# A change to a kernel

A Trainium2 kernel in raw Bass. Each change is traced through the code before it is run; then its result is given, and at the end why.

## The inputs

From the reference program:

~~~python
kernel_name = 'mk_perceiver_d1_seqx_r2_6412f3'
~~~

The reference program's inputs, by name, type and shape:

~~~text
x: float32 [1, 512, 1024]
ctx_512: float32 [1, 8192, 256]
L0_xattn_Wq: float32 [1024, 1024]
L0_xattn_Wkv_expand: float32 [2048, 256]
L0_xattn_Wout: float32 [1024, 1024]
L0_attn_w_gate: float32 [5632, 1024]
L0_attn_norm_gate: float32 [1024]
L0_attn_w_down: float32 [1024, 2816]
L0_attn_norm_down: float32 [2816]
L0_ffn_rms_weight: float32 [1024]
L0_ffn_router_w: float32 [1024, 8]
L0_ffn_w_gate: float32 [8, 1024, 512]
L0_ffn_w_up: float32 [8, 1024, 512]
L0_ffn_w_down: float32 [8, 512, 1024]
L0_ffn_sw_gate: float32 [1024, 512]
L0_ffn_sw_up: float32 [1024, 512]
L0_ffn_sw_down: float32 [512, 1024]
~~~

## The kernel

This version passes the check below. Parts that the changes do not touch are left out, as marked.

~~~python
from contextlib import ExitStack
import concourse.bass as bass
from concourse import mybir
P = 128
TOK, DM, LAT = 512, 1024, 256
NT = TOK // P
KD = DM // P
KL = LAT // P
NH, HD = 16, 64
NPAIR = NH // 2
FB, KB = 2816, 22
GC, GW = 11, 256
NE, FE, KE = 8, 512, 4
NGRP = NE + 1
RAW = 2048
NABS = 2 * GC + GC
# ... lines 17 to 20 left out
XT_TILES = MAXT + 2
HEAD = ((0, 0), (0, 1), (0, 2), (1, 0), (1, 1), (1, 2), (0, 3), (1, 3))
BLK0 = NS - 1
GATHER = (XT_TILES - BLK0) * R
DRAM_TILES = MAXT + NT + 2
NZERO = (XT_TILES - NS) * R // (P // 2)
TB = (0, 1)
TB_FIRST = (2, 5)
GBK = (0, 1, 3, 4)
AB = (2, 5)
# ... lines 31 to 43 stand in the diff
AORD = (9, 10)
RORD = (0, 2, 1, 3, 4, 5, 6, 7, 8, 9, 10)
HTB = ((2, 3, 2), (2, 3, 2), (2, 3, 4), (5, 4, 2))
HTW = ((None, None, 1), (3, 2, 4), (6, 5, None), (None, 9, 7))
DB = ((0, 1), (6, 7), (0, 1), (2, 3))
MAGIC = 12582912.0
RSQRT0 = 1597463007
HBLK = [(3, 0), (2, 512), (0, 896), (1, 1024)]
SOFF = dict(HBLK)
TBLK = [(0, 0), (1, 512), (3, 896), (2, 1024)]
TOFF = dict(TBLK)
STRIP = 1280
# ... lines 56 to 58 left out
ALU, ACT, AX = mybir.AluOpType, mybir.ActivationFunctionType, mybir.AxisListType
def program(nc, x, ctxT, wv, wqk, wo, wbit, n_gate, n_down, n_rms, wrt, wmoe, out, rows_dram):
    es = ExitStack()
    with es:
# ... lines 63 to 67 left out
        class Region:
            def __init__(self, at):
                self.at = at
            def __call__(self, name, shape, dt):
# ... lines 72 to 74 left out
                t = nc.alloc_sbuf_tensor_at(name, shape, dt, offset=self.at)
# ... lines 76 to 85 left out
        ONEF = keep("ONEF", [P, P], f32)
# ... lines 87 to 90 left out
        ACCW = keep("ACCW", [P, NABS], f32)
# ... lines 92 to 94 left out
        RT = keep("RT", [P, 512], f32)
# ... lines 96 to 105 left out
        WS = RT[:, 24:26]
# ... lines 107 to 126 left out
        OTH = a("OTH", [P, KD, TOK], f32r)
        OTL = a("OTL", [P, KD, TOK], f32r)
# ... lines 129 to 139 left out
        PR = [a(f"PR{h}", [P, STRIP], f32) for h in range(2)]
        RA = [a(f"RA{j}", [P, RAW], f32) for j in range(5)]
        CTX = nc.alloc_sbuf_tensor_at("CTX", [P, KL, TOK], f32, offset=V.manual_sbuf_range[0])
        WVH = nc.alloc_sbuf_tensor_at("WVH", [P, KL, DM], f32r, offset=OTH.manual_sbuf_range[0])
        WVL = nc.alloc_sbuf_tensor_at("WVL", [P, KL, DM], f32r, offset=OTL.manual_sbuf_range[0])
        XN = [nc.alloc_sbuf_tensor_at(f"XN{t}", [P, DM], f32, offset=T.manual_sbuf_range[0])
              for t, T in enumerate((PR[0], PR[1], QH, KH))]
        w = [Region(T.manual_sbuf_range[0]) for T in (XTH, XTL, V, CTH, WQH)]
        WOH = [w[m](f"WOH{m}", [P, 2, DM], f32r) for m in range(4)]
# ... lines 149 to 154 stand in the diff
            return Region(start + offset)(name, shape, dt)
        b = Region(start)
        TD1 = b("TD1", [P, 16, DM], bf16)
        TX = [nc.alloc_sbuf_tensor_at(f"TX{c}", [P, KD, 2 * GW], bf16, offset=T.manual_sbuf_range[0])
              for c, T in ((2, WOL[1]), (3, WOH[1]))]
        def gate_buffer(c):
            return TG[c % 4] if c % 4 < 2 else TX[c % 4 - 2]
        HQ = b("HQ", [P, FB], bf16)
        b.at = start + 38912
# ... lines 164 to 170 left out
        RD = b("RD", [P, RAW], f32)
        SG = [b(f"SG{t}", [P, GW], f32) for t in range(2)]
        assert b.at == RA[1].manual_sbuf_range[0]
# ... lines 174 to 178 left out
        JUNK = at("JUNK", [P, RAW], bf16, 83968)
# ... lines 180 to 182 left out
        WH[1:] = [c(f"WH{m}", [P, RAW * 2], f32r) for m in (1, 2)]
# ... lines 184 to 186 left out
        XT = nc.alloc_sbuf_tensor_at("XT", [P, KD, TAIL_R], f32, offset=HTH.manual_sbuf_range[0] + 4 * KE * 2 * R)
        assert c.at == HB.manual_sbuf_range[0]
        WH[0] = c("WH0", [P, RAW * 2], f32r)
        WL[0] = c("WL0", [P, RAW * 2], f32r)
        EX = c("EX", [P, KD, 2, R], f32r)
        UT = c("UT", [P, 3, R], f32)
        XT0 = nc.alloc_sbuf_tensor_at("XT0", [P, KD, TAIL_R], f32, offset=UT.manual_sbuf_range[0])
        XH0 = nc.alloc_sbuf_tensor_at("XH0", [P, KD, P], f32r, offset=HTH.manual_sbuf_range[0])
        HX = nc.alloc_sbuf_tensor_at("HX", [P, KE, 2 * R], f32r, offset=HTH.manual_sbuf_range[0])
        assert c.at <= TG[0].manual_sbuf_range[0]
        c.at = TG[0].manual_sbuf_range[0]
        WL[1:] = [c(f"WL{m}", [P, RAW * 2], f32r) for m in (1, 2)]
        HT1H = c("HT1H", [P, KE, P], f32r)
        HT1L = c("HT1L", [P, KE, P], f32r)
        RC = RB + [c(f"RC{j}", [P, RAW], f32) for j in (4, 5)]
        H3 = c("H3", [P, NT, DM], f32)
        assert c.at == RA[1].manual_sbuf_range[0]
        HE = Region(a.at)("HE", [P, FE], f32)
        SR = Region(a.at)("SR", [P, KE, R], f32)
        kept = Region(H3.manual_sbuf_range[0])
# ... lines 207 to 212 left out
        RB16 = [RB[j][:, :].bitcast(i16)[:, 0:RAW] for j in range(4)]
        RD2 = nc.alloc_sbuf_tensor_at("RD2", [P, RAW], f32, offset=HQT[0].manual_sbuf_range[0])
        RIN = {i: nc.alloc_sbuf_tensor_at(f"RIN{i}", [P, RAW], f32, offset=T.manual_sbuf_range[0] + at)
# ... lines 216 to 218 left out
        r = Region(TG[0].manual_sbuf_range[0])
        NR = r("NR", [P, DM], f32)
        H3T = [r(f"H3T{t}", [P, KD, P], f32) for t in range(2)]
        H3T += [nc.alloc_sbuf_tensor_at(f"H3T{t}", [P, KD, P], f32, offset=T.manual_sbuf_range[0])
                for t, T in ((2, HT1H), (3, HTH))]
        g = Region(RC[0].manual_sbuf_range[0])
# ... lines 225 to 229 left out
        bank = [BK[i // 3][:, i % 3 * 512:i % 3 * 512 + 512] if i < 6 else BK[i - 4][:, :] for i in range(8)]
        S = {}
        def s(name):
            if name not in S:
                S[name] = sem(name)
            return S[name]
        for n in ("const", "v_eps", "sqrt", "ln",
                  "x_in0", "x_in1", "x_in2", "x_in3", "ctx_in", "ctx_in2", "norm_in",
                  "xn", "xn_a", "wq_pe", "xt_pe", "xt_hi", "xt_lo", "ct_hi", "ct_lo", "wv_hi", "wv_lo", "v_pe", "v_ev", "wv_in",
                  "wq_hi", "wq_a", "q_pe", "k_pe", "q_hi", "q_lo", "k_hi", "k_lo", "vp_hi", "vp_lo", "s_pe",
                  "nmax", "exp", "rsum", "pn", "t_pe", "pt_hi", "pt_lo", "av_pe", "ot_hi", "ot_lo",
                  "nd_in", "nr_in", "gscale", "raw_d", "raw_8", "rnd_d", "ternd", "hst", "hmx", "wo_hi", "wo_d", "wo_p", "x2",
                  "y_tile", "hnd", "wsum", "wsum_pe", "wscale", "zq", "zt_pe", "xq",
# ... lines 243 to 249 left out
        free_a = [sem(f"free_a{j}") for j in range(5)]
        in_x = [sem(f"raw_x{j}") for j in range(2)]
        sum_x = [sem(f"sum_x{j}") for j in range(2)]
# ... lines 253 to 280 left out
        def col(k):
            return SM[:, 4 * k:4 * k + 4]
        def inv_sqrt(e, v, q, dst, sync_value):
# ... lines 284 to 289 left out
            o(e.tensor_scalar(t, t, -0.5, 1.5, ALU.mult, ALU.add))
# ... lines 291 to 305 left out
        def root(e, v, q):
            roots[0] += 1
            e.wait_ge(s("v_eps"), roots[0])
            e.activation(q, v, ACT.Sqrt).then_inc(s("sqrt"), 1)
# ... lines 310 to 317 left out
        def row_scale(e):
            e.tensor_scalar(col(2), MV[:, :, 1:2].rearrange("p a b -> p (a b)"), 1e-5, None, ALU.add)\
# ... lines 320 to 324 left out
        def tile_stats(e, t, eps):
# ... lines 326 to 332 left out
            o(e.tensor_scalar(col(2)[:, one], MV[:, t, 1:2], 1e-5, eps, ALU.add, ALU.mult))
            o(e.tensor_tensor(col(2)[:, one], col(2)[:, one], MV[:, t, 1:2], ALU.add))
        @blk.sync
        def _(e):
# ... lines 337 to 343 left out
            e.dma_start(RX[1][:, 0:STRIP], wqk[0]).then_inc(in_x[1], 16)
            def qk_load(c):
                e.wait_ge(free_a[0], c + 1)
                src = wqk[c] if isinstance(c, int) else wqk[bass.ds(c, 1), :, :].rearrange("a p n -> p (a n)")
                e.dma_start(RA[0][:, 0:STRIP], src).then_inc(in_a[0], 16)
            def sum_load(j, chunk, uses):
                if uses is not None:
                    e.wait_ge(free_a[j], uses)
                src = wbit[chunk] if isinstance(chunk, int) else \
                    wbit[bass.ds(chunk, 1), :, :].rearrange("a p n -> p (a n)")
                e.dma_start(RA[j][:, :], src).then_inc(in_a[j], 16)
            def wo_load(m):
                e.dma_start(RA[WO_SLOTS[m]][:, :], wo[m]).then_inc(in_a[WO_SLOTS[m]], 16)
            for n in range(4):
                sum_load(1 + n, 4 + n, None)
            e.dma_start(RX[0][:, :], wbit[8]).then_inc(in_x[0], 16)
            qk_load(1)
            e.dma_start(RX[1][:, :], wbit[9]).then_inc(in_x[1], 16)
            for j in (1, 2, 3):
                sum_load(j, 11 + j, 1)
            sum_load(4, 10, 1)
            e.dma_start(WR[:, :, :], wrt).then_inc(s("norm_in"), 16)
            def pair_loads(c):
# ... lines 367 to 396 stand in the diff
            def down_load(i, name):
                e.dma_start(down_raw(i)[:, :], wbit[2 * GC + i]).then_inc(s(name) if isinstance(name, str) else name, 16)
            e.wait_ge(s("wo_d"), 2)
            for n in range(4):
                bit_load(n, 4 + n, "tern", 1 + n)
            down_load(1, "raw_d")
            e.wait_ge(s("y_tile"), NT)
            e.dma_start(ND[:, :], n_down.partition_broadcast(P)).then_inc(s("nd_in"), 16)
            for n in range(4):
                bit_load(n, 8 + n, "tern_a", 1 + n)
            down_load(0, in_x[0])
            down_load(2, in_x[1])
# ... lines 409 to 411 left out
            down_load(3, "raw_e")
# ... lines 413 to 417 left out
            for n in range(2):
                bit_load(2 + n, 2 * GC + 6 + n, "tern", 15 + n)
            for n in range(2):
                bit_load(n, 2 * GC + 4 + n, "tern", 17 + n)
            e.wait_ge(s("ternd"), DORD.index(1) + 1)
            down_load(9, "raw_d")
            bit_load(0, 2 * GC + 10, "ternd", DORD.index(4) + 1)
            e.wait_ge(s("h"), 8 + 4 * GC)
            e.dma_start(NR[:, :], n_rms.partition_broadcast(P)).then_inc(s("nr_in"), 16)
            def group_loads(gi, first):
                for j in (1, 2, 3, 0, 4, 5) if first else range(6):
                    if first and j == 0:
                        e.wait_ge(s("tern_a"), AORD.index(10) + 5)
                    elif first and j < 4:
                        e.wait_ge(s("ternd"), DORD.index((10, 5, 6, 7)[j]) + 1)
# ... lines 433 to 468 left out
            with e.Fori(1, NE) as gi:
                group_loads(gi + 1, False)
                n, t0 = group_of(e, gi)
                with e.Fori(0, n) as i:
# ... lines 473 to 477 left out
            with e.Fori(0, n) as i:
# ... lines 479 to 491 left out
        def _(e):
            for ins in (e.memset(IDF[:, :], 0.0), e.memset(IDB[:, :], 0.0), e.memset(MASK[:, :], 0.0),
                        e.memset(TRI[:, :], 1.0), e.memset(ONEB[:, :], 1.0), e.memset(ONEF[:, :], 1.0),
# ... lines 495 to 511 left out
            def w_split(c, second=False):
                for q, at in enumerate((slice(0, WQA * P), slice(WQA * P, STRIP))):
# ... lines 514 to 517 left out
                    e.wait_ge(s(("wq_pe" if second else "k_pe", "q_pe")[q]), c)
                    hi, lo = (T[:, :, :].rearrange("p a b -> p (a b)")[:, at] for T in (WQH, WQL))
                    e.tensor_tensor(hi.rearrange("p (a b) -> p a b", b=P), RA[0][:, at].rearrange("p (a b) -> p a b", b=P),
                                    ONEF[:, :].rearrange("p (a b) -> p a b", a=1).to_broadcast([P, (WQA, STRIP // P - WQA)[q], P]),
                                    ALU.mult).then_inc(s("wq_hi"), 1)
                    e.wait_ge(s("wq_hi"), c * 2 + q + 1)
                    e.tensor_tensor(lo, RA[0][:, at], hi.bitcast(f32), ALU.subtract)\
                        .then_inc((s("wq_a"), free_a[0])[q], 1)
# ... lines 526 to 532 left out
            e.tensor_tensor(WVL[:, 1, 0:512], RA[0][:, DM:DM + 512], WVH[:, 1, 0:512].bitcast(f32),
                            ALU.subtract).then_inc(free_a[0], 1)
            for q, at in enumerate((slice(0, WQA * P), slice(WQA * P, STRIP))):
                if q == 0:
                    e.wait_ge(s("xn"), 3)
                e.wait_ge(s("wq_hi"), q + 1)
                hi, lo = (T[:, :, :].rearrange("p a b -> p (a b)")[:, at] for T in (WQH, WQL))
                e.tensor_tensor(lo, RX[1][:, at], hi.bitcast(f32), ALU.subtract).then_inc((s("wq_a"), free_a[0])[q], 1)
            w_split(1, True)
            v_lo(0)
            with e.Fori(2, NPAIR) as c:
                w_split(c)
                v_lo(c - 1)
            def wo_lo(m):
# ... lines 547 to 556 stand in the diff
                e.tensor_tensor(HB[:, t, cs], HB[:, t, cs], ND[:, cs], ALU.mult).then_inc(s("hnd"), 1)
            e.wait_ge(s("nd_in"), 16)
            for t in range(NT):
                norm_down(t, t, 0, 2 * GW)
            with e.Fori(1, 4) as it:
                for t in range(NT):
                    norm_down(t, it * 4 + t, it * (2 * GW), 2 * GW)
            own["pool"] = Own(e, "pself")
            def newton(n):
                o = own["pool"]
# ... lines 567 to 569 left out
                for step in range(3):
                    o(e.tensor_tensor(a, y, y, ALU.mult))
                    o(e.tensor_tensor(b, a, xh, ALU.mult))
                    o(e.tensor_tensor(b, b, CST[:, 0:2], ALU.add))
# ... lines 574 to 598 left out
            with e.Fori(2, NE + 1) as gi:
                waits(e, ("m_hi", gi * 6 + 6))
                at = slice(RAW, 2 * RAW)
# ... lines 602 to 611 left out
        def _(e):
            own["dve"] = o = Own(e, "dself")
            e.sem_inc(s("ot_lo"), 1)
# ... lines 615 to 626 left out
            def row_norm(t):
                e.wait_ge(s("ln"), 1)
                e.tensor_scalar(XN[t][:, :], XRES[:, t, :], col(0)[:, t:t + 1], col(1)[:, t:t + 1], ALU.mult, ALU.add)\
# ... lines 630 to 652 left out
            def absum_x(j, column):
                e.wait_ge(in_x[j], 16 + 16 * j)
                e.tensor_reduce(ACCW[:, column:column + 1], RX[j][:, :], AX.X, ALU.add, apply_absolute_value=True)\
                    .then_inc(sum_x[j], 1)
            def absum(j, column, n):
                e.wait_ge(in_a[j], n)
                e.tensor_reduce(ACCW[:, column], RA[j][:, :], AX.X, ALU.add, apply_absolute_value=True)\
                    .then_inc(free_a[j], 1)
# ... lines 661 to 667 left out
            def row_maxima(c):
                for h in range(2):
                    for n, (i, off) in enumerate(HBLK):
                        if h == 0 and n != 2:
                            e.wait_ge(s("s_pe"), c * 3 + (1, 2, 0, 3)[n])
                        ins = e.tensor_reduce(NM[:, h, i:i + 1], STR[h][:, off:off + P * (i + 1)], AX.X, ALU.max,
# ... lines 674 to 676 left out
            def normalise(c):
                for h in range(2):
# ... lines 679 to 681 left out
                    for n, (i, off) in enumerate(HBLK):
                        v = PR[h][:, off:off + P * (i + 1)]
# ... lines 684 to 691 left out
            def out_lo(c):
                at = bass.ds(c, 1)
                e.wait_ge(s("ot_hi"), c + 1)
                e.tensor_tensor(OTL[:, at, :].rearrange("p a n -> p (a n)"), bank[7],
                                OTH[:, at, :].rearrange("p a n -> p (a n)").bitcast(f32), ALU.subtract)\
                    .then_inc(s("ot_lo"), 1)
            def wo_lo(m):
                e.wait_ge(s("wo_hi"), WO_ORDER.index(m) + 1)
                e.tensor_tensor(WOL[m][:, :, :], r3(RA[WO_SLOTS[m]][:, :], 2), WOH[m][:, :, :].bitcast(f32),
                                ALU.subtract).then_inc(s("wo_d"), 1)
            def pair(c, more):
# ... lines 703 to 707 left out
                if more:
                    absum(2, bass.ds(c * 3 + 10, 1), c * 16 + 16)
                else:
                    wo_lo(0)
                out_lo(c - 1)
            absum(2, slice(5, 6), 16)
            k_split(0)
            absum(4, slice(7, 8), 16)
            q_split(0)
            absum_x(1, 9)
            with e.Fori(1, NPAIR - 1) as c:
                pair(c, True)
            pair(NPAIR - 1, False)
            row_maxima(NPAIR - 1)
            normalise(NPAIR - 1)
# ... lines 723 to 729 stand in the diff
                o(e.tensor_scalar(MC[:, 1:2], bank[7][:, 1:2], 1.0 / (FB * DM), 1e-5, ALU.mult, ALU.max))
                e.reciprocal(SW[:, :], MC[:, :]).then_inc(s("wscale"), 1)
            def gate_rows(t):
                one = slice(t, t + 1)
                e.wait_ge(s("y_tile"), t + 1)
                for q in range(2):
                    v = XRES[:, t, q * 512:q * 512 + 512]
                    ins = e.tensor_tensor(v, bank[YB[t][q]], v, ALU.add)
                ins.then_inc(s("x2"), 1)
                e.wait_ge(s("x2"), t + 1)
                tile_stats(e, t, 1e-8)
# ... lines 741 to 749 stand in the diff
                o(e.tensor_scalar(col(8)[:, one], col(8)[:, one], col(5)[:, one], 127.0, ALU.mult, ALU.mult))
                if t >= 2:
                    e.wait_ge(s("zt_pe"), t - 1)
                o(e.tensor_scalar(ZQ[t % 2][:, :].bitcast(i16), zt[:, :], col(8)[:, one], None, ALU.mult))
                e.tensor_copy(ZQ[t % 2][:, :], ZQ[t % 2][:, :].bitcast(i16)).then_inc(s("zq"), 1)
# ... lines 755 to 768 stand in the diff
                e.tensor_scalar(dst, RB16[j], 1.0, -1.0, ALU.min, ALU.max).then_inc(s("tern"), 1)
            def gate_weights(c):
                dst = gate_buffer(c)
                for q in range(2):
                    ternary(dst[:, 4 * q:4 * q + 4, :].rearrange("p a b -> p (a b)"), 2 * (c % 2) + q, 2 * c + q)
            def down_rows(i):
                T, k = (TD2, 2 * i - 16) if isinstance(i, int) and i >= 8 else (TD1, 2 * i)
                return T[:, bass.ds(k, 2), :].rearrange("p a b -> p (a b)")
            def down_clamp(i):
                raw = down_raw(i)[:, :].bitcast(i16)[:, 0:RAW]
                e.wait_ge(s("rnd_d"), RORD.index(i) + 1)
# ... lines 780 to 790 left out
            def unit_max(u, at, width, t0=0, t1=NT):
                waits(e, ("hnd", u * 4 + t1))
                e.tensor_reduce(AMAX[:, bass.ds(u, 1), t0:t1].rearrange("p a b -> p (a b)"),
                                HB[:, t0:t1, bass.ds(at, width)], AX.X, ALU.max, apply_absolute_value=True)\
# ... lines 795 to 837 left out
            def last_maximum(unit, t0, at, width, normed):
                e.wait_ge(s("hnd"), normed)
                e.tensor_reduce(AMAX[:, unit, t0:t0 + 2], HB[:, t0:t0 + 2, at:at + width], AX.X, ALU.max,
                                apply_absolute_value=True).then_inc(s("hmx"), 1)
            def hidden_root(t0, stats, units):
# ... lines 843 to 850 left out
                o(e.scalar_tensor_tensor(out=x, in0=var, scalar=1e-8, in1=x, op0=ALU.add, op1=ALU.add))
                o(e.tensor_scalar(SEED[:, two], x.bitcast(i32), 1, None, ALU.logical_shift_right))
                o(e.tensor_scalar(y.bitcast(i32), SEED[:, two], -1.0, float(RSQRT0), ALU.mult, ALU.add))
                e.tensor_scalar(x, x, -0.5, None, ALU.mult).then_inc(s("hst"), 1)
            def hidden_scale(t0, maxima, units):
# ... lines 856 to 858 left out
                for t in range(t0, t0 + 2):
                    ins = e.tensor_reduce(col(11)[:, t:t + 1], AMAX[:, 0:units, t:t + 1].rearrange("p a b -> p (a b)"),
                                          AX.X, ALU.max)
# ... lines 862 to 877 left out
            def second_residual(t):
                for q in range(2):
                    v = XRES[:, t, q * 512:q * 512 + 512]
                    e.wait_ge(s("d_pe"), 2 * t + q + 1)
                    ins = e.scalar_tensor_tensor(out=v, in0=bank[DB[t][q]], scalar=col(8)[:, t:t + 1], in1=v,
                                                 op0=ALU.mult, op1=ALU.add)
# ... lines 884 to 886 left out
            def split(gi, m, qs=(0, 1)):
                for q in qs:
                    j = 2 * m + q
                    e.wait_ge(s("m_hi"), gi * 6 + (M_FIRST[j] if isinstance(gi, int) and gi == 1 else j) + 1)
                    e.tensor_tensor(WL[m][:, q * RAW:q * RAW + RAW], RC[j][:, :],
                                    WH[m][:, q * RAW:q * RAW + RAW].bitcast(f32), ALU.subtract)\
# ... lines 893 to 904 left out
            def first_rows_lo():
                e.wait_ge(s("et_hi"), NS * 3 + 1)
                e.tensor_tensor(EX[:, :, 1, P:R], XT0[:, :, :], EX[:, :, 0, P:R].bitcast(f32), ALU.subtract)
                for q in range(2):
                    ks = slice(4 * q, 4 * q + 4)
                    e.wait_ge(s("x_in1"), 17 + q)
                    e.tensor_tensor(EX[:, ks, 1, 0:P], r3(bank[TB_FIRST[q]], 4), XH0[:, ks, :].bitcast(f32),
                                    ALU.subtract).then_inc(s("et_lo"), 1)
            def routed_lo(t, at=TB):
                for q in range(2):
                    ks = slice(4 * q, 4 * q + 4)
                    e.wait_ge(s("et_hi"), t * 3 + q + 1)
                    ins = e.tensor_tensor(EX[:, ks, 1, 0:P], r3(bank[at[q]], 4), EX[:, ks, 0, 0:P].bitcast(f32), ALU.subtract)
# ... lines 918 to 922 left out
            def gate_sum(t, q):
                waits(e, ("gate_a", t * 3 + q + 1))
                v = SR[:, 2 * q:2 * q + 2, :]
                e.tensor_tensor(v, routed_columns(2 * q, 2, 0), v, ALU.add).then_inc(s("hsum"), 1)
            def routed_product(t):
                waits(e, ("gate_a", t * 3 + 3))
                for n, (f, m) in enumerate(((0, 2), (2, 1), (3, 1))):
# ... lines 930 to 934 left out
                    ins = e.tensor_tensor(v, u, v, ALU.add)
# ... lines 936 to 939 left out
            def routed_hidden_lo(t, q):
                ks = slice(2 * q, 2 * q + 2)
                e.wait_ge(s("ht_hi"), t * 2 + q + 1)
                e.tensor_tensor(HX[:, ks, R:R + TAIL_R], SR[:, ks, P:R], HX[:, ks, P:R].bitcast(f32), ALU.subtract)
                e.tensor_tensor(HX[:, ks, R + TAIL_R:2 * R], SR[:, ks, 0:P], HX[:, ks, 0:P].bitcast(f32), ALU.subtract)\
# ... lines 945 to 964 left out
            def shared_result(t, n, at=2):
                waits(e, ("y2_pe", n + 2))
                for q in range(2):
                    v = XRES[:, t, q * 512:q * 512 + 512]
                    ins = e.tensor_tensor(v, bank[at + q], v, ALU.add)
                ins.then_inc(s("ys_d"), 1)
            def result(t):
# ... lines 972 to 974 left out
                for q in range(2):
                    v = XY[YTAIL, q * 512:q * 512 + 512]
                    ins = e.tensor_tensor(v, bank[6 + q][YTAIL, :], v, ALU.add)
                ins.then_inc(s("ys_d"), 1)
            def router_rows(t):
# ... lines 980 to 983 left out
                o(e.scalar_tensor_tensor(out=H3[:, t, :], in0=XRES[:, t, :], scalar=col(1)[:, one], in1=NR[:, :],
                                         op0=ALU.add, op1=ALU.mult))
# ... lines 986 to 1005 left out
            for ks in HGRP:
                hidden_integers(1, *ks)
# ... lines 1008 to 1021 left out
            for ks in HGRP:
                hidden_integers(2, *ks)
# ... lines 1024 to 1063 left out
            e.tensor_tensor(MSB[:, :, :], M0B[:, 0, :, :], M0B[:, 1, :, :], ALU.add).then_inc(s("slots_m"), 1)
# ... lines 1065 to 1071 left out
            o(e.tensor_scalar(CTF[:, 1:9], NEF[:, :], float(R), 1.0, ALU.is_gt, ALU.add))
            for k in (2, 3):
                o(e.scalar_tensor_tensor(out=CTF[:, 1:9], in0=NEF[:, :], scalar=float(k * R), in1=CTF[:, 1:9],
                                         op0=ALU.is_gt, op1=ALU.add))
            for k in range(1, NE):
                o(e.tensor_tensor(CTF[:, 11 + k:12 + k], CTF[:, 10 + k:11 + k], CTF[:, k:k + 1], ALU.add))
            o(e.tensor_tensor(CTF[:, 31:32], CTF[:, 18:19], CTF[:, 8:9], ALU.add))
            e.tensor_copy(CNT[:, :], CTF[0:1, :]).then_inc(s("cnt"), 1)
            for t in range(NT):
                ins = e.scalar_tensor_tensor(out=AT[:, t, :], in0=CTF[:, 11:19], scalar=float(R),
                                             in1=POS[:, 8 * t:8 * t + 8], op0=ALU.mult, op1=ALU.add)
# ... lines 1083 to 1086 left out
            o(e.tensor_reduce(SLF[:, :], SLM[:, :, :, :].rearrange("p k t e -> p (k t) e"), AX.X, ALU.add))
            e.tensor_scalar(SLOT[:, :, :].rearrange("p a b -> p (a b)"), SLF[:, :], float(-BLK0 * R), None, ALU.add)\
# ... lines 1089 to 1091 left out
            o(e.tensor_scalar(WT[:, 2, :], WT[:, 1, :], 1.0, None, ALU.add))
# ... lines 1093 to 1120 left out
            with e.Fori(1, NE) as gi:
                n, t0 = group_of(e, gi)
                with e.Fori(0, n) as i:
# ... lines 1124 to 1126 left out
            with e.Fori(0, n) as i:
# ... lines 1128 to 1134 left out
            def routed(t, name="fin"):
                v = XRES[:, t, :]
                e.wait_ge(s(f"fin_in{t}"), 16)
                o(e.scalar_tensor_tensor(out=v, in0=GA[:, t, :], scalar=WT[:, 0, t:t + 1], in1=v,
                                         op0=ALU.mult, op1=ALU.add))
                e.wait_ge(s(f"fin_b{t}"), 16)
                e.scalar_tensor_tensor(out=v, in0=GB[:, t, :], scalar=WT[:, 1, t:t + 1], in1=v,
                                       op0=ALU.mult, op1=ALU.add).then_inc(s(name), 1)
# ... lines 1143 to 1149 left out
            for q in range(2):
                v = XRES[:, 2, q * 512:q * 512 + 512]
                ins = e.tensor_tensor(v, bank[4 + q], v, ALU.add)
# ... lines 1153 to 1156 left out
            for q in range(2):
# ... lines 1158 to 1160 left out
                e.tensor_tensor(v, bank[2 + q], v, ALU.add).then_inc(s("fin"), 1)
        @blk.scalar
        def _(e):
# ... lines 1164 to 1194 left out
            root(e, col(2), col(3))
            for q, at in enumerate((slice(0, WQA * P), slice(WQA * P, STRIP))):
                if q == 0:
                    e.wait_ge(in_x[1], 16)
# ... lines 1199 to 1207 left out
            def absum(j, column, n):
                e.wait_ge(in_a[j], n)
                e.activation(RA[j][:, :], RA[j][:, :], ACT.Abs, accum_out=ACCW[:, column]).then_inc(free_a[j], 1)
            def absum_kept(j, chunk, n, last):
                if last:
                    e.wait_ge(*last)
                e.wait_ge(in_a[j], n)
                e.activation(JUNK[:, :], RA[j][:, :], ACT.Abs, accum_out=ACCW[:, chunk:chunk + 1])\
                    .then_inc(free_a[j], 1)
# ... lines 1217 to 1219 left out
            def q_split(c):
                e.wait_ge(s("q_pe"), c + 1)
# ... lines 1222 to 1225 left out
            def exponentials(c):
                for h in range(2):
                    for n, (i, off) in enumerate(HBLK):
                        if n != 2:
                            e.wait_ge(s("nmax"), c * 6 + 3 * h + (1, 2, 0, 3)[n])
                        ins = e.activation(PR[h][:, off:off + P * (i + 1)], STR[h][:, off:off + P * (i + 1)],
                                           ACT.Exp, bias=NM[:, h, i:i + 1], accum_out=RS[:, h, i:i + 1])
                    ins.then_inc(s("exp"), 1)
            def probs_hi(c):
                for h in range(2):
                    e.wait_ge(s("t_pe"), c * 2 + h + 1)
                    e.activation(PTH[h][:, :], STR[h][:, 0:STRIP], ACT.Copy).then_inc(s("pt_hi"), 1)
            def out_hi(c):
                e.wait_ge(s("av_pe"), c + 1)
                e.activation(OTH[:, bass.ds(c, 1), :].rearrange("p a n -> p (a n)"), bank[7], ACT.Copy)\
# ... lines 1241 to 1244 left out
            absum(1, slice(4, 5), 16)
            absum(3, slice(6, 7), 16)
            q_split(0)
            e.wait_ge(in_x[0], 16)
            e.activation(RX[0][:, :], RX[0][:, :], ACT.Abs, accum_out=ACCW[:, 8:9]).then_inc(sum_x[0], 1)
            e.wait_ge(s("v_ev"), 2 * NT)
            values_hi(0)
            e.preload_act_table(ACT.Exp)
            def wo_hi(m):
                j = WO_SLOTS[m]
                e.wait_ge(in_a[j], 16 * WO_IN[m])
                e.activation(WOH[m][:, :, :], r3(RA[j][:, :], 2), ACT.Copy).then_inc(s("wo_hi"), 1)
            def pair(c, more):
                exponentials(c - 1)
                k_split(c)
                probs_hi(c - 1)
# ... lines 1261 to 1291 stand in the diff
                    .then_inc(s("xq"), 1)
            def rounded(j, use):
                if not isinstance(use, int) or use:
                    e.wait_ge(in_b[j], use * 16)
# ... lines 1296 to 1302 stand in the diff
                e.activation(raw[:, :].bitcast(i16)[:, 0:RAW], raw[:, :], ACT.Copy, scale=SW[:, 1:2])\
                    .then_inc(s("rnd_d"), 1)
            def down_sign(i):
                raw = down_raw(i)[:, :].bitcast(i16)[:, 0:RAW]
# ... lines 1307 to 1321 stand in the diff
            rounded(0, 1)
            rounded(1, 1)
            rows_out(1)
            root(e, col(2)[:, 2:3], col(3)[:, 2:3])
            rounded(2, 1)
            rounded(3, 1)
            rows_out(2)
            e.wait_ge(s("y_tile"), NT)
            sign(2, 0)
            root(e, col(2)[:, 3:4], col(3)[:, 3:4])
# ... lines 1332 to 1336 left out
            def head_block(n):
# ... lines 1338 to 1343 left out
                if c:
                    e.wait_ge(s("h"), 9 + HEAD.index((0, t)))
# ... lines 1346 to 1349 left out
            rounded(0, 2)
            head_block(7)
            rounded(1, 2)
# ... lines 1353 to 1357 left out
            def group(c):
# ... lines 1359 to 1361 left out
                rounded(j, use)
                gate_block(c, 2)
                gate_block(c, 3)
                rounded(j + 1, use)
# ... lines 1366 to 1388 left out
            def split(gi, t0, ms=(0, 1, 2), qs=(0, 1)):
                for m in ms:
                    if t0 is not None:
                        e.wait_ge(s(("gate_pe", "up_pe", "y2_pe")[m]), t0 + 1 if m == 2 else t0 * (2, 4)[m])
                    for q in qs:
                        e.wait_ge(in_c[2 * m + q], gi * 16 + 16)
                        e.activation(WH[m][:, q * RAW:q * RAW + RAW], RC[2 * m + q][:, :], ACT.Copy)\
                            .then_inc(s("m_hi"), 1)
            def router_root(t):
                root(e, col(2)[:, t:t + 1], col(3)[:, t:t + 1])
# ... lines 1399 to 1409 left out
            e.wait_ge(s("rnd_d"), RORD.index(3) + 1)
# ... lines 1411 to 1413 left out
            e.wait_ge(s("ternd"), DORD.index(3) + 1)
# ... lines 1415 to 1479 left out
            def tile(t):
# ... lines 1481 to 1485 left out
                for q in range(2):
                    ks = slice(2 * q, 2 * q + 2)
                    waits(e, ("hsum", t * 5 + q + 1))
                    ins = e.activation(SR[:, ks, :], SR[:, ks, :], ACT.Silu)
                ins.then_inc(s("gate_a"), 1)
                for q in range(2):
                    ks = slice(2 * q, 2 * q + 2)
                    e.wait_ge(s("eh"), t * 2 + q + 1)
                    e.activation(HX[:, ks, 0:R], SR[:, ks, :], ACT.Copy).then_inc(s("ht_hi"), 1)
# ... lines 1495 to 1507 left out
            with e.Fori(1, NE) as gi:
                n, t0 = group_of(e, gi)
                with e.Fori(0, n) as i:
# ... lines 1511 to 1513 left out
            with e.Fori(0, n) as i:
# ... lines 1515 to 1523 left out
        def _(e):
# ... lines 1525 to 1554 left out
            e.wait_ge(free_a[0], 1)
# ... lines 1556 to 1561 left out
            def part(ks, hi, lo, at):
                return [(WQH[:, at + k, :], WQL[:, at + k, :], hi[:, k, :], lo[:, k, :]) for k in ks]
            def project_first(c):
# ... lines 1565 to 1572 left out
                e.wait_ge(s("ot_lo"), c)
                three(e, bank[7], part(range(KL), CTH, CTL, 4), True, True).then_inc(s("k_pe"), 1)
            def project_rest(c):
                e.wait_ge(free_a[0], c + 2)
                three(e, bank[6], part(range(4, KD), XTH, XTL, KL), False, True).then_inc(s("q_pe"), 1)
            def scores(c):
# ... lines 1579 to 1581 left out
                                 skip_group_check=True)
                e.wait_ge(s("q_lo"), c + 1)
                e.wait_ge(s("k_lo"), c + 1)
                for i, off in HBLK:
                    w = P * (i + 1)
                    q = slice(i * P, i * P + P)
                    for j, (a, b) in enumerate(((QH, KH), (QH, KLo), (QL, KH))):
                        for h in range(2):
                            rows = slice(HD * h, HD * h + HD)
                            m = e.matmul(STR[h][:, off:off + w], a[rows, q], b[rows, 0:w], start=False, stop=j == 2,
# ... lines 1592 to 1599 stand in the diff
                        for j in range(i + 1):
                            at = TOFF[j] + (i - j) * P
                            m = e.transpose(STR[h][:, at:at + P], PR[h][:, off + j * P:off + j * P + P], IDF[:, :])
                    m.then_inc(s("t_pe"), 1)
            def attend(c, more):
                if more:
                    e.wait_ge(s("k_lo"), c + 2)
                e.wait_ge(s("vp_lo"), c + 1)
                for n, (V1, P1, h) in enumerate(((VH, PTH, 0), (VL, PTH, 0), (VH, PTH, 1), (VL, PTH, 1),
                                                 (VH, PTL, 0), (VH, PTL, 1))):
# ... lines 1610 to 1624 left out
            with e.Fori(1, NPAIR) as c:
# ... lines 1626 to 1629 left out
                scores(c)
            def wout(t, q, ks, first, last):
                cs = slice(q * 512, q * 512 + 512)
                return three(e, bank[YB[t][q]],
                             [(OTH[:, k, t * P:t * P + P], OTL[:, k, t * P:t * P + P],
                               WOH[k // 2][:, k % 2, cs], WOL[k // 2][:, k % 2, cs]) for k in ks], first, last)
            def rows_t(t):
                e.wait_ge(s("zq"), t + 1)
                for k in range(KD):
                    m = e.transpose(bank[ZB[t]].bitcast(bf16)[:, k * P:k * P + P], ZQ[t % 2][:, k * P:k * P + P],
# ... lines 1640 to 1667 stand in the diff
                    m = e.matmul(bank[out], XQ[:, k, t * P:t * P + P], weights[:, k, :],
                                 start=k == 0, stop=k == KD - 1)
                m.then_inc(s("g_pe"), 1)
            def gate_group(c, p, weights, name, n):
                e.wait_ge(s(name), n)
                for t in range(NT):
                    e.wait_ge(s("h"), 4 * c + t + 1)
                    gate_block(weights, 4 * p + t, t)
            for n, (c, t) in enumerate(HEAD):
# ... lines 1677 to 1683 left out
            for c in (2, 3):
                e.wait_ge(s("tern_a"), 2 * c - 2)
                for t in range(NT):
                    e.wait_ge(s("h"), 9 + HEAD.index((c - 2, t)))
# ... lines 1688 to 1712 left out
            def down_ready(i):
                if i in AORD:
                    e.wait_ge(s("ternd"), DORD.index(8) + 1)
                    e.wait_ge(s("tern_a"), AORD.index(i) + 5)
                else:
                    e.wait_ge(s("ternd"), DORD.index(i) + 1)
            e.wait_ge(s("h"), 8 + 32 + LAST.index((8, 3)) + 1)
# ... lines 1720 to 1730 left out
            for q in range(2):
                e.wait_ge(s("h"), 8 + 32 + LAST.index((9, 2 + q)) + 1)
# ... lines 1733 to 1752 left out
            for g, ks in enumerate(HGRP):
                e.wait_ge(s("hqt"), 7 + g)
                down_part(2, 0, *ks)
# ... lines 1756 to 1803 left out
            def high_weights(m, row, ks, first, last):
                for k in ks:
                    ins = e.matmul(bank[m], EX[:, k, row, 0:P], WH[m][:, k * FE:k * FE + FE],
                                   start=first and k == ks[0], stop=last and k == ks[-1])
                return ins
            def low_weights(m, ks, last):
                for k in ks:
                    ins = e.matmul(bank[m], EX[:, k, 0, 0:P], WL[m][:, k * FE:k * FE + FE],
                                   start=False, stop=last and k == ks[-1])
# ... lines 1813 to 2002 left out
            with e.Fori(0, tiles_first[0]) as i:
                routed_tile(i + NS, 1)
            with e.Fori(2, NE) as gi:
                n, t0 = group_of(e, gi)
                with e.Fori(0, n) as i:
                    routed_tile(t0 + i, gi)
            n, t0 = group_of(e, NE)
            with e.Fori(0, n) as i:
# ... lines 2011 to 2013 left out
def kernel(**inputs):
# ... lines 2015 to 2021 left out
    def halves(a):
        n, p, w = a.shape
        return a.reshape(n, p, w // RAW, RAW).transpose(0, 2, 1, 3).reshape(-1, p, RAW)
    wkv = g["L0_xattn_Wkv_expand"]
    wq_c = chunks(g["L0_xattn_Wq"].T, P).reshape(NPAIR, P, KD * P)
    wk_c = chunks(wkv[:DM].T, P).reshape(NPAIR, P, KL * P)
    wg = g["L0_attn_w_gate"]
    gate_up = np.concatenate([wg[:FB].T.reshape(DM, GC, 1, GW), wg[FB:].T.reshape(DM, GC, 1, GW)], axis=2)
    gate_c = halves(chunks(gate_up.reshape(DM, 2 * FB), 2 * GW).reshape(GC, P, KD * 2 * GW))
    down_c = g["L0_attn_w_down"].T.reshape(GC, 2, P, DM).transpose(0, 2, 1, 3).reshape(GC, P, RAW)
    def expert(wgate, wup, wdown):
        def rows(a, k):
            return a.reshape(k, P, -1).transpose(1, 0, 2).reshape(1, P, 2 * RAW)
# ... lines 2035 to 2038 left out
    arrays = {
        "x": g["x"][0],
        "ctxT": g["ctx_512"][0, :TOK].T.reshape(KL, P, TOK).transpose(1, 0, 2),
        "wv": wkv[DM:].T.reshape(KL, P, DM).transpose(1, 0, 2).reshape(P, RAW),
        "wqk": np.concatenate([wq_c[:, :, :4 * P], wk_c, wq_c[:, :, 4 * P:]], axis=2),
        "wo": g["L0_xattn_Wout"].T.reshape(4, 2, P, DM).transpose(0, 2, 1, 3).reshape(4, P, RAW),
        "wbit": np.concatenate([gate_c, down_c], axis=0),
# ... lines 2046 to 2058 left out
~~~

## The check

Each version is built for the chip and then run in the instruction-level simulator with its race detector on. The run must end, and the outputs must be finite and agree with the reference within bounds. A version can fail by a data race, a semaphore race, a deadlock, NaN or inf, wrong values, a read of memory that it has not written, or a refusal by the build. The simulator fills memory that was never written with NaN and refuses most reads of bytes that still belong to an earlier tile.

## Change 1, to the kernel above

~~~diff
--- before.py
+++ after.py
@@ -31,13 +31,13 @@
 HB3 = ((4, 5), (6, 1), (4, 5), (6, 1))
 VB = ((6, 7, 0, 1), (2, 3, 4, 5))
 WO_SLOTS = (4, 3, 0, 2)
-WO_IN = (6, 8, 9, 8)
+WO_IN = (4, 8, 9, 8)
 YB = ((6, 0), (1, 2), (4, 5), (3, 7))
 ZB = (0, 1, 4, 3)
 WQA = 6
 WARM = 20
 HGRP = ((0, 8), (8, 16), (16, 22))
-WO_ORDER = (0, 1, 3, 2)
+WO_ORDER = (3, 0, 1, 2)
 M_FIRST = (2, 3, 4, 5, 0, 1)
 LAST = ((8, 0), (8, 1), (9, 0), (9, 1), (10, 0), (10, 1), (8, 2), (8, 3), (9, 2), (9, 3), (10, 2), (10, 3))
 DORD = (0, 2, 1, 3, 4, 5, 6, 7, 8)
@@ -149,6 +149,7 @@
         WOL = [w[m + m // 3](f"WOL{m}", [P, 2, DM], f32r) for m in range(4)]
         last = Region(a.at)
         ZERO = last("ZERO", [P, DM // 2], f32)
+        RP = nc.alloc_sbuf_tensor_at("RP", [P, RAW], f32, offset=PR[0].manual_sbuf_range[0])
         RX = [nc.alloc_sbuf_tensor_at(f"RX{j}", [P, RAW], f32, offset=T[0].manual_sbuf_range[0])
               for j, T in enumerate((PTH, PTL))]
         def at(name, shape, dt, offset):
@@ -367,30 +368,34 @@
                 qk_load(c)
                 for j in (1, 2, 3):
                     sum_load(j, c * 3 + 8 + j, c)
-            for c in (2, 3, 4):
-                pair_loads(c)
-                sum_load(4, (11, 31, 32)[c - 2], c)
-            with e.Fori(5, NPAIR - 1) as c:
+            pair_loads(2)
+            sum_load(4, 11, 2)
+            with e.Fori(3, NPAIR - 1) as c:
                 pair_loads(c)
             qk_load(NPAIR - 1)
-            e.wait_ge(free_a[4], 5)
+            e.wait_ge(free_a[4], 3)
             wo_load(0)
-            sum_load(1, 30, NPAIR - 1)
+            e.wait_ge(free_a[2], NPAIR - 1)
+            wo_load(3)
             e.wait_ge(free_a[3], NPAIR - 1)
             wo_load(1)
-            e.wait_ge(free_a[2], NPAIR - 1)
-            wo_load(3)
             e.wait_ge(free_a[0], NPAIR + 1)
             wo_load(2)
-            sum_load(1, 0, NPAIR)
+            sum_load(1, 0, NPAIR - 1)
             e.wait_ge(s("wo_d"), 1)
             sum_load(4, 3, None)
             e.wait_ge(s("wo_p"), 1)
+            sum_load(2, 1, None)
+            e.wait_ge(s("wo_p"), 2)
             sum_load(3, 2, None)
-            e.wait_ge(s("wo_p"), 2)
-            sum_load(2, 1, None)
+            e.wait_ge(s("t_pe"), 2 * NPAIR)
+            e.dma_start(RP[:, :], wbit[30]).then_inc(in_x[0], 16)
+            e.wait_ge(s("wo_d"), 2)
+            sum_load(0, 31, None)
             e.wait_ge(s("ot_lo"), NPAIR + 1)
             e.dma_start(NG[:, :], n_gate.partition_broadcast(P)).then_inc(s("norm_in"), 16)
+            e.wait_ge(sum_x[0], 2)
+            e.dma_start(RP[:, :], wbit[32]).then_inc(in_x[0], 16)
             def bit_load(j, chunk, name, uses):
                 e.wait_ge(s(name), uses)
                 e.dma_start(RB[j][:, :], wbit[chunk]).then_inc(in_b[j], 16)
@@ -547,10 +552,11 @@
                 e.wait_ge(s("wo_hi"), WO_ORDER.index(m) + 1)
                 e.tensor_tensor(WOL[m][:, :, :], r3(RA[WO_SLOTS[m]][:, :], 2), WOH[m][:, :, :].bitcast(f32),
                                 ALU.subtract).then_inc(s("wo_p"), 1)
+            e.wait_ge(s("q_pe"), NPAIR)
+            wo_lo(3)
             wo_lo(1)
             e.wait_ge(s("pn"), 4 * NPAIR)
             v_lo(NPAIR - 1)
-            wo_lo(3)
             def norm_down(t, n, at, width):
                 e.wait_ge(s("hst"), n + 1)
                 cs = bass.ds(at, width)
@@ -723,7 +729,14 @@
             probs_lo(NPAIR - 1)
             wo_lo(2)
             out_lo(NPAIR - 1)
-            absum(1, slice(0, 1), 16 * (NPAIR + 1))
+            absum(1, slice(0, 1), 16 * NPAIR)
+            def weight_totals():
+                for j in range(2):
+                    e.wait_ge(sum_x[j], (3, 1)[j])
+                for j, n in ((0, NPAIR + 2), (1, NPAIR), (2, NPAIR), (3, NPAIR), (4, 4)):
+                    e.wait_ge(free_a[j], n)
+                e.tensor_reduce(WS[:, 0:1], ACCW[:, 0:2 * GC], AX.X, ALU.add)
+                e.tensor_reduce(WS[:, 1:2], ACCW[:, 2 * GC:NABS], AX.X, ALU.add).then_inc(s("wsum"), 1)
             def weight_scales():
                 e.wait_ge(s("wsum_pe"), 1)
                 o(e.tensor_scalar(MC[:, 0:1], bank[7][:, 0:1], 1.0 / (2 * FB * DM), 1e-5, ALU.mult, ALU.max))
@@ -741,9 +754,15 @@
                 e.sem_inc(s("v_eps"), 1)
                 veps[0] += 1
                 zt = Z[t % 2]
+                if t == 0:
+                    e.wait_ge(s("norm_in"), 32)
                 o(e.scalar_tensor_tensor(out=zt[:, :], in0=XRES[:, t, :], scalar=col(1)[:, one], in1=NG[:, :],
                                          op0=ALU.add, op1=ALU.mult))
+                if t == 0:
+                    weight_totals()
                 o(e.tensor_reduce(col(6)[:, one], zt[:, :], AX.X, ALU.max, apply_absolute_value=True))
+                if t == 0:
+                    weight_scales()
                 inv_sqrt(e, col(2)[:, one], col(3)[:, one], col(5)[:, one], veps[0])
                 o(e.tensor_scalar(col(7)[:, one], col(6)[:, one], col(5)[:, one], 1e-5, ALU.mult, ALU.max))
                 o(e.reciprocal(col(8)[:, one], col(7)[:, one]))
@@ -755,14 +774,6 @@
             def gate_scale(ts):
                 e.tensor_scalar(col(9)[:, ts], col(7)[:, ts], MC[:, 0:1], 1.0 / 127.0, ALU.mult, ALU.mult)\
                     .then_inc(s("gscale"), 1)
-            for j in range(2):
-                e.wait_ge(sum_x[j], 1)
-            for j, n in ((1, NPAIR + 1), (2, NPAIR), (3, NPAIR), (4, 6)):
-                e.wait_ge(free_a[j], n)
-            e.tensor_reduce(WS[:, 0:1], ACCW[:, 0:2 * GC], AX.X, ALU.add)
-            e.tensor_reduce(WS[:, 1:2], ACCW[:, 2 * GC:NABS], AX.X, ALU.add).then_inc(s("wsum"), 1)
-            e.wait_ge(s("norm_in"), 32)
-            weight_scales()
             gate_rows(0)
             def ternary(dst, j, n):
                 e.wait_ge(s("rnd"), n + 1)
@@ -1261,31 +1272,36 @@
                 if more:
                     absum(1, bass.ds(c * 3 + 9, 1), c * 16 + 16)
                 else:
-                    absum(1, slice(30, 31), 16 * NPAIR)
+                    wo_hi(3)
                 q_split(c)
                 if more:
                     if isinstance(c, int):
-                        absum(4, slice(*((10, 11), (11, 12), (31, 32), (32, 33))[c - 1]), c * 16 + 16)
+                        absum(4, slice(9 + c, 10 + c), c * 16 + 16)
                     absum(3, bass.ds(c * 3 + 11, 1), c * 16 + 16)
                 else:
                     wo_hi(0)
                     wo_hi(1)
                 out_hi(c - 1)
                 values_hi(c)
-            for c in (1, 2, 3, 4):
+            for c in (1, 2):
                 pair(c, True)
-            with e.Fori(5, NPAIR - 1) as c:
+            with e.Fori(3, NPAIR - 1) as c:
                 pair(c, True)
             pair(NPAIR - 1, False)
             exponentials(NPAIR - 1)
-            wo_hi(3)
             probs_hi(NPAIR - 1)
             e.wait_ge(s("vp_lo"), NPAIR)
             wo_hi(2)
-            absum_kept(4, 3, 16 * 7, None)
-            absum_kept(3, 2, 16 * (NPAIR + 1), (free_a[4], 6))
             out_hi(NPAIR - 1)
-            absum_kept(2, 1, 16 * (NPAIR + 1), (free_a[3], NPAIR))
+            absum_kept(4, 3, 16 * 5, None)
+            absum_kept(2, 1, 16 * (NPAIR + 1), (free_a[4], 4))
+            absum_kept(3, 2, 16 * (NPAIR + 1), (free_a[2], NPAIR))
+            def absum_late(chunk, n):
+                e.wait_ge(in_x[0], 16 * n)
+                e.activation(RP[:, :], RP[:, :], ACT.Abs, accum_out=ACCW[:, chunk:chunk + 1]).then_inc(sum_x[0], 1)
+            absum_late(30, 2)
+            absum(0, slice(31, 32), 16 * (WO_IN[2] + 1))
+            absum_late(32, 3)
             def rows_out(t):
                 e.wait_ge(s("zt_pe"), t + 1)
                 e.activation(XQ[:, :, t * P:t * P + P], r3(bank[ZB[t]].bitcast(bf16), 8), ACT.Copy)\
@@ -1296,7 +1312,7 @@
                 e.activation(RB16[j], RB[j][:, :], ACT.Copy, scale=SW[:, 0:1]).then_inc(s("rnd"), 1)
             def rounded_down(i):
                 raw = down_raw(i)
-                arrived, n = {0: (in_x[0], 2), 1: (s("raw_d"), 1), 2: (in_x[1], 3), 3: (s("raw_e"), 1),
+                arrived, n = {0: (in_x[0], 4), 1: (s("raw_d"), 1), 2: (in_x[1], 3), 3: (s("raw_e"), 1),
                               4: (in_b[0], 6), 5: (in_b[1], 6), 6: (in_b[2], 5), 7: (in_b[3], 5),
                               8: (s("raw_8"), 1), 9: (s("raw_d"), 2), 10: (in_b[0], 7)}[i]
                 e.wait_ge(arrived, n * 16)
@@ -1307,15 +1323,14 @@
                 e.wait_ge(s("rnd_d"), RORD.index(i) + 1)
                 e.activation(TD2[:, 2 * i - 16:2 * i - 14, :].rearrange("p a b -> p (a b)"), raw, ACT.Sign)\
                     .then_inc(s("tern_a"), 1)
+            root(e, col(2)[:, 0:1], col(3)[:, 0:1])
             e.wait_ge(s("wscale"), 1)
             def sign(c, j):
                 q = j % 2
                 e.wait_ge(s("rnd"), 2 * c + q + 1)
                 e.activation(TX[c - 2][:, 4 * q:4 * q + 4, :].rearrange("p a b -> p (a b)"), RB16[j], ACT.Sign)\
                     .then_inc(s("tern_a"), 1)
-            rounded(0, 0)
-            root(e, col(2)[:, 0:1], col(3)[:, 0:1])
-            for j in range(1, 4):
+            for j in range(4):
                 rounded(j, 0)
             rows_out(0)
             root(e, col(2)[:, 1:2], col(3)[:, 1:2])
@@ -1592,8 +1607,8 @@
                                          skip_group_check=True)
                     if i != 2:
                         m.then_inc(s("s_pe"), 1)
-            def transposes(c):
-                for h in range(2):
+            def transposes(c, heads=(0, 1)):
+                for h in heads:
                     for n, (i, off) in enumerate(HBLK):
                         if n < 2:
                             e.wait_ge(s("pn"), c * 4 + 2 * h + n + 1)
@@ -1640,28 +1655,39 @@
                                     IDB[:, :])
                 m.then_inc(s("zt_pe"), 1)
             e.wait_ge(s("wo_d"), 1)
+            def wout_part(ks, low):
+                for k in ks:
+                    for O, W in (((OTH, WOL),) if low else ((OTH, WOH), (OTL, WOH))):
+                        e.matmul(bank[YB[0][0]], O[:, k, 0:P], W[k // 2][:, k % 2, 0:512], start=False, stop=False)
             wout(0, 0, (0, 1), True, False)
             e.wait_ge(s("wo_p"), 1)
-            wout(0, 0, (2, 3), False, False)
-            transposes(NPAIR - 1)
+            e.wait_ge(s("ot_lo"), NPAIR)
+            wout(0, 0, (6,), False, False)
+            e.wait_ge(s("wo_hi"), WO_ORDER.index(1) + 1)
+            wout_part((2, 3), False)
+            transposes(NPAIR - 1, (0,))
+            e.wait_ge(s("wo_p"), 2)
+            wout_part((2, 3), True)
+            transposes(NPAIR - 1, (1,))
             attend(NPAIR - 1, False)
-            wout(0, 1, range(4), True, False)
+            wout(0, 1, (0, 1, 2, 3, 6), True, False)
             e.wait_ge(s("wo_d"), 2)
             wout(0, 1, (4, 5), False, False)
             wout(0, 0, (4, 5), False, False)
-            e.wait_ge(s("wo_p"), 2)
-            wout(0, 0, (6,), False, False)
-            wout(0, 1, (6,), False, False)
             e.wait_ge(s("ot_lo"), NPAIR + 1)
             wout(0, 0, (7,), False, True)
             wout(0, 1, (7,), False, True).then_inc(s("y_tile"), 1)
-            e.wait_ge(s("wsum"), 1)
-            e.matmul(bank[7][:, 0:2], ONEF[:, :], WS[:, :], start=True, stop=True).then_inc(s("wsum_pe"), 1)
             for t in range(1, NT):
                 wout(t, 0, range(KD), True, True)
                 if t == 3:
                     e.wait_ge(s("wscale"), 1)
-                wout(t, 1, range(KD), True, True).then_inc(s("y_tile"), 1)
+                if t == 1:
+                    wout(t, 1, range(2), True, False)
+                    e.wait_ge(s("wsum"), 1)
+                    e.matmul(bank[7][:, 0:2], ONEF[:, :], WS[:, :], start=True, stop=True).then_inc(s("wsum_pe"), 1)
+                    wout(t, 1, range(2, KD), False, True).then_inc(s("y_tile"), 1)
+                else:
+                    wout(t, 1, range(KD), True, True).then_inc(s("y_tile"), 1)
                 rows_t(t - 1)
             def gate_block(weights, out, t):
                 for k in range(KD):
~~~

### Trace

1. Hunks in order.
- Constants: `WO_IN[0]` 6→4; `WO_ORDER` becomes (3,0,1,2).
- `RP`: new 8192-byte f32 view at PR[0].
- SP queue: slots 1 and 4 lose chunks 30, 31, 32. The wo order is 0,3,1,2. Chunks 30 and 32 go to RP on `in_x[0]`, chunk 31 to RA[0].
- Pool: `wo_lo(3)` moves first, behind `q_pe`.
- DVE: `absum(1,...)` count changes. Totals and scales move inside `gate_rows(0)`.
- ACT: `wo_hi(3)` moves into the last pair, `out_hi` moves earlier, late absums are added, `rounded_down(0)` takes n=4, root 0 comes before `wscale`.
- PE: `transposes` gains `heads`, wout for tile 0 is re-cut (banks 6, 0), and the wsum matmul (bank 7) moves into t==1.

2. RA[4] loads: chunk 7 (1), chunk 10 (2), chunk 11 (3), wo 0 (4), chunk 3 (5). ACT waits 32 for c=1 and 48 for c=2, then `WO_IN[0]`=4 → 64, then `16 * 5`. Frees: DVE 1, ACT 2, 3, kept 4. The load of wo 0 waits 3, and the totals and the next JUNK writer wait 4. All agree.

3. RA[1]: chunk 4, chunk 12, then c=2..6 gives 15..27, so 7 loads. The in-loop wait at c=6 is 112. Frees reach 7, and `sum_load(1, 0, NPAIR - 1)` waits 7. It is load 8, and DVE waits `16 * NPAIR` = 128. The free becomes 8, as the totals ask.

4. RA[2]: seven loads, wo 3 is the 8th (`WO_IN[3]`=8) and chunk 1 the 9th (144). RA[3] has wo 1 as 8th and chunk 2 as 9th. Pool's first `wo_p` now comes from `wo_lo(3)`, which reads RA[2], and `sum_load(2, 1, None)` follows `wo_p` ≥ 1. The second comes from `wo_lo(1)` on RA[3], before chunk 2. ACT's reads of the same slots precede through `wo_hi`. JUNK writers chain as 4, 2, 3 through `free_a[4]` 4 and `free_a[2]` 8.

5. RA[0]: wv plus qk 1..7 is 8 loads, wo 2 is the 9th, chunk 31 the 10th. `absum(0, ..., 16 * (WO_IN[2] + 1))` waits 160. Does chunk 31 overwrite wo 2 early? `e.wait_ge(s("wo_d"), 2)` follows DVE's `wo_lo(2)`, itself behind `wo_hi` ≥ 4. Pool frees reach 9, ACT gives 10 = NPAIR + 2.

6. ACCW coverage: 0 (DVE), 1, 2, 3 (kept), 4–7, 8 and 9, 10 and 11, 12–29 (three per pair, c=1..6), 30, 31, 32. All 33 columns are written, each behind a wait in `weight_totals`.

7. `in_x[0]`: chunk 8 gives 16, chunk 30 gives 32, chunk 32 gives 48, down 0 gives 64. Can two DMAs be in flight together on this semaphore? Chunk 30 is issued after `t_pe` 16, long after ACT consumed chunk 8. Chunk 32 waits `sum_x[0]` ≥ 2. Down 0 follows waits on `tern_a`, hence `wscale`, hence `sum_x[0]` ≥ 3. The Trainium skill's DMA page warns about sharing a semaphore between DMAs in flight; here each is consumed first.

8. Is WOH[3] written over live CTH? `wo_hi(3)` itself waits only for `in_a[2]`, but ACT has passed `k_split(7)` in that pair. `k_pe` is raised by the last `part(range(KL), CTH, CTL, 4)` matmul; the wait in `k_split` is left out, though it consumes that result. WOH[3] is 8192 bytes, CTH 4096, so the rest lies on the next tensor, presumably CTL, read by the same matmuls.

9. WOL[3] sits at WQH and takes 8192 bytes of WQH plus WQL (5120 each). Pool now writes it before `pn`. `e.wait_ge(s("q_pe"), NPAIR)` closes this: `q_pe` 8 comes from `project_rest(7)`, the last reader of WQH and WQL.

10. PE, tile 0, bank 6: ks (0,1), then 6, then (2,3) high, (2,3) low, (4,5), (7). k=6 needs WOH[3]/WOL[3] (`wo_p` ≥ 1) and OTL[6]: `ot_lo` starts at 1 and `out_lo(6)` makes it 8, the value waited for. `wout_part(False)` gives OTH·WOH and OTL·WOH of WOH[1] behind `wo_hi` ≥ 3. The low part gives OTH·WOL[1] behind `wo_p` ≥ 2. The three products are complete. No new start touches bank 6, and transposes write STR banks 0–5. Bank 0 gets ks 0–3 and 6, then 4,5, then 7: complete.

11. Cycles around the last pair. PE waits `wo_hi` 3 before `transposes(7)`. ACT does `wo_hi(3)`, (0), (1) before `exponentials(7)`, and their loads need `free_a[2]` and `free_a[3]` of 7, produced in pair 6. Pool's `wo_lo(1)` needs `wo_hi` 3 and the `q_pe` wait ahead of it, and comes before its `pn` wait. `ot_lo` 8 needs ACT's `out_hi(6)`, also before the exponentials. No cycle.

12. Cycles around the totals. `y_tile` 1 needs `ot_lo` 9, from `out_hi(7)`, now ahead of the kept absums. DVE waits `sum_x[0]` 3; SP issues chunk 30 after `t_pe` 16, chunk 31 after `wo_d` 2, chunk 32 after `sum_x` 2. ACT consumes them in that order and then waits `v_eps`, which DVE raised before the totals. PE runs wout(1,0), two ks of wout(1,1), then waits `wsum`; DVE has only needed tile 0 so far. `wscale` releases ACT, and root 0 has already run for `inv_sqrt`. It closes.

13. wsum matmul in bank 7: the open group is in bank 2, so the start clears nothing of it. Bank 7's last readers precede `ot_lo` 9. The next writer, wout(3,1), waits `wscale`, behind DVE's reads.

14. RP over PR[0] and 3072 bytes of PR[1]. PR's last readers are the transposes, closed by `t_pe` ≥ 2·NPAIR. What later tensor shares those bytes? RD and SG end at RA[1]; from the c region TG[0] is RA[1]−69632. HB (45056 bytes) from start+38912 ends at 83968, JUNK's offset, which fits TG[0] being there. TG ends at start+100352 and RD begins at start+143360, where RP ends. The 43008 bytes between would match TD2 12288, ND 11264, XQ 8192 and two HQT of 5632. That is an inference, as the lines are left out. ND and XQ are written after `wscale` at the earliest, so after RP's last read. JUNK is far below.

15. Do NG or Z[0] share RA[0] or RP? NG is loaded while chunk 31 or 30 may be live, and Z[0] is now written before the `free_a` waits. Their offsets are left out. The size match in step 14 does not settle whether they share RP's bytes. RA[0] stays unsettled too, but no printed line puts either there. `norm_in` ≥ 32 now guards NG at its first read.

16. Weighing: every count and order seen closes, and no cycle appears. The riskiest new access is the DMA into RP, closed against PR by `e.wait_ge(s("t_pe"), 2 * NPAIR)` and between its uses by `sum_x[0]`. What remains is a possible overlap in hidden placements, a data race if anything. The forecast is a pass.

Verdict before the run: it passes the check (chance of passing: 80 in 100).

### Result

The version passed the check. It also gave the right result on a Trainium2 chip.

## Why change 1 passed

A near version failed with a data race:

~~~text
RaceCondition: Single-core race (core 0)
READ(OTH_77) without proper synchronization with prior op WRITE(OTH_77) which is Activation instruction #146, but this READ is only synchronized with Activation instructions through #144.
Prior Instruction I-2610 : ACT Activation wait:S[av_pe]>=7 out=[dt.float32r@OTH_77_set+3072:[[4096, 128], [1, 512]]] in=[dt.float32@BK7_set:[[512, 128], [1, 512]], 0, 1, 0] func=ActivationFunctionType.Copy  update:S[ot_hi]++1
[cut]
~~~

From that version to this one:

~~~diff
--- before.py
+++ after.py
@@ -1662,4 +1662,5 @@
             wout(0, 0, (0, 1), True, False)
             e.wait_ge(s("wo_p"), 1)
+            e.wait_ge(s("ot_lo"), NPAIR)
             wout(0, 0, (6,), False, False)
             e.wait_ge(s("wo_hi"), WO_ORDER.index(1) + 1)
~~~

The change moves `wout(0, 0, (6,), False, False)` ahead of the last `transposes` and `attend`, so its operands lose their old cover. In the kernel before the change, k=6 came after `transposes(NPAIR - 1)`. Its `pn` waits depend on `row_maxima(7)` and `exponentials(7)`, which follow DVE's `out_lo(6)` and ACT's `out_hi(6)` in program order.

Now `e.wait_ge(s("ot_lo"), NPAIR)` covers them. DVE starts with `e.sem_inc(s("ot_lo"), 1)`, and `out_lo(0)` to `out_lo(6)` add seven, so 8 means that `out_lo(6)` is done. That instruction itself waited for `ot_hi` ≥ 7, so OTH[6] is written too.

The near version lacks only this line. Its message names the pair's write: wait `S[av_pe]>=7`, output at `OTH_77_set+3072`, which is 6 × 512, hence `out_hi(6)`, ACT #146. The read was ordered only through #144. The remaining guards are `wo_d` ≥ 1, which proves `wo_lo(0)` and the `wo_hi(0)` before it, and `wo_p` ≥ 1, which proves `wo_lo(3)` and the `wo_hi(3)` before it. ACT issues `wo_hi(3)`, `wo_hi(0)`, `wo_hi(1)` and only then `out_hi(6)`, so with `out_hi(6)` as #146, `wo_hi(0)` is #144, the bound in the message. The reader is not named; likely it is the k=6 matmul.

The deciding rule comes from the code and the message: a read on another engine than the write needs a semaphore chain that reaches the write. The pass also covers the chip, where the result was right.

The trace in hindsight. The forecast was right. Step 10 decided it: `ot_lo` 8 comes from `out_lo(6)`, the very wait the near version lacked. It argued from OTL and did not spell out the link through `ot_hi` to OTH. Step 8 rested on a left-out wait in `k_split` and on "presumably CTL". Step 14 inferred placements from a size match of 43008 bytes, and step 15 left RA[0] and RP open. The pass shows no conflict in those placements.

To carry over. When one term of an accumulation is moved ahead of a phase whose waits had ordered its operands, find for each operand the semaphore value that proves its last write, and follow it to every writing engine.
